# A change to a kernel

A Trainium2 kernel in raw Bass. Each change is traced through the code before it is run; then its result is given, and at the end why.

## The inputs

From the reference program:

~~~python
kernel_name = 'mk_adj_resnorm_d4_adj_r2_a3e782'
~~~

The reference program's inputs, by name, type and shape:

~~~text
x: float32 [64, 128, 128]
adj: float32 [128, 128]
L0_gnn_W1: float32 [256, 128]
L0_gnn_b1: float32 [256]
L0_gnn_g1: float32 [256]
L0_gnn_be1: float32 [256]
L0_gnn_W2: float32 [128, 256]
L0_gnn_b2: float32 [128]
L0_gnn_g2: float32 [128]
L0_gnn_be2: float32 [128]
L1_gnn_W1: float32 [128, 128]
L1_gnn_b1: float32 [128]
L1_gnn_W2: float32 [128, 128]
L1_gnn_b2: float32 [128]
L2_gnn_W_lin: float32 [128, 128]
L2_gnn_W_val: float32 [128, 128]
L2_gnn_a: float32 [4, 32]
L2_gnn_W_out: float32 [128, 128]
L2_gnn_src: int32 [256]
L2_gnn_dst: int32 [256]
L3_gnn_Wg0: float32 [128, 128]
L3_gnn_bg0: float32 [128]
L3_gnn_Wg1: float32 [128, 128]
L3_gnn_bg1: float32 [128]
L3_gnn_Wih: float32 [4, 512, 128]
L3_gnn_Whh: float32 [4, 512, 128]
L3_gnn_bih: float32 [4, 512]
L3_gnn_bhh: float32 [4, 512]
~~~

## The kernel

This version passes the check below. Parts that the changes do not touch are left out, as marked.

~~~python
from contextlib import ExitStack
import numpy as np
import concourse.bass as bass
from concourse import mybir
from concourse.alu_op_type import AluOpType as ALU
FP = mybir.dt.float32
ACT = mybir.ActivationFunctionType
AX = mybir.AxisListType
B, N, D = 64, 128, 128
HID = 256
E = 256
HEADS = 4
# ... lines 13 to 20 left out
COLS = ["b1a", "b1b", "g1a", "g1b", "be1a", "be1b", "b2", "g2", "be2", "l1b1", "l1b2", "bg0", "bg1", "att"]
# ... lines 22 to 27 left out
PROBES = 15
# ... lines 29 to 31 left out
TINY = 1e-30
# ... lines 33 to 48 left out
def build(nc, x, adj, adj_t, cols, mats, wih, whh, edges, out, stop=99):
    ctx = ExitStack()
    with ctx:
        def sb(name, *shape, dt=FP):
            return ctx.enter_context(nc.sbuf_tensor(name, [N, *shape], dt))
        def sem(name):
            return ctx.enter_context(nc.semaphore(name))
        bank = [ctx.enter_context(nc.psum_tensor(f"bank{k}", [128, 512], FP)) for k in range(8)]
        X = sb("X", B * D)
        H = sb("H", NC0 * B * N)
        V2 = H[:, 0:B * D]
        HT = H[:, B * D:2 * B * D]
        OT = sb("OT", B * N)
        adj_sb = sb("adj_sb", N)
        adjT_sb = sb("adjT_sb", N)
        col = sb("col", NCOL)
        mat = sb("mat", len(MATS) * 128)
        wih_sb = sb("wih_sb", SKIPS, 4 * D)
        whh_sb = sb("whh_sb", SKIPS, 4 * D)
        edge_i = sb("edge_i", 4, dt=mybir.dt.int32)
        identw = sb("identw", N + 2)
        ident = identw[:, 1:N + 1]
        above = identw[:, 0:N]
        ones = sb("ones", N)
        probe_idx = sb("probe_idx", PROBES)
        part_idx = sb("part_idx", 1)
        edge_idx = sb("edge_idx", E)
        head_mask = sb("head_mask", HEADS)
        sm = sb("sm", 64)
        AhT = sb("AhT", N)
# ... lines 79 to 91 stand in the diff
        rup = sb("rup", N)
        hot = sb("hot", N)
        zup = sb("zup", N)
        Z = sb("Z", N)
        gam = sb("gam", N)
        sg = sb("sg", 96)
        ZT = sb("ZT", N)
        U = sb("U", N)
        UT = sb("UT", N)
        buf = [[sb(f"buf{k}{h}", GW) for h in range(2)] for k in range(3)]
        feed = [sb(f"feed{h}", GW) for h in range(2)]
        wide = [sb(f"wide{h}", 2 * GW) for h in range(2)]
        st0 = sb("st0", NC0, G, 6)
        st1 = sb("st1", G, 6)
        stx = sb("stx", B, 6)
        mean = sb("mean", B)
        rstd = sb("rstd", B)
        lnt = sb("lnt", 4, B)
        bnp = sb("bnp", 16)
        b2b = sb("b2b", D)
# ... lines 112 to 119 stand in the diff
        both = sb("both", E)
        srcT = sb("srcT", 2, N)
        log_adj = sb("log_adj", E)
        same_f = sb("same_f", E)
        same_b = sb("same_b", E)
        far_f = sb("far_f", E)
        far_b = sb("far_b", E)
        a_blk = sb("a_blk", HEADS)
        le, pr, scf, scb = [OT[:, k * 2 * E:(k + 1) * 2 * E].rearrange("p (c e) -> p c e", c=2) for k in range(4)]
        logit, attn = [OT[:, k * 2 * E:(k + 1) * 2 * E].rearrange("p (c e) -> p c e", c=2) for k in (4, 5)]
        bsum = sb("bsum", 4 * SKIPS)
        gate = [OT[:, h * 4 * GW:(h + 1) * 4 * GW].rearrange("p (g c) -> p g c", g=4) for h in range(2)]
        cell = [OT[:, (8 + h) * GW:(9 + h) * GW] for h in range(2)]
        tcel = [OT[:, (10 + h) * GW:(11 + h) * GW] for h in range(2)]
        hprev = [OT[:, (12 + h) * GW:(13 + h) * GW] for h in range(2)]
        fc = [OT[:, (14 + h) * GW:(15 + h) * GW] for h in range(2)]
        s_adj, s_x, s_w, s_store = sem("adj_in"), sem("x_in"), sem("weights_in"), sem("stored")
        s_const = sem("constants_built")
# ... lines 138 to 144 stand in the diff
        a0 = stage_sems("l0a", "fed agg agg_copied hid hid_copied stats")
        c0 = stage_sems("l0c", "relu mm copied")
        d0 = stage_sems("l0d", "affine tr added")
        f1 = stage_sems("l1", "normed fed agg agg_copied hid hid_relu val val_copied res added")
        g2 = stage_sems("l2a", "normed fed tr tr_copied proj q_copied v_copied gath gath_copied lrelu logit logit_copied")
        h2 = stage_sems("l2b", "vals weighted agg agg_copied res added")
        k3 = stage_sems("l3a", "normed fed agg agg_copied lin lin_biased lin_relu agg2 agg2_copied lin2 lin2_biased lin2_relu")
        m3 = stage_sems("lstm", "gates gates_read cell tanh_cell h prod")
        o3 = stage_sems("out", "fed tr added normed")
        block = ctx.enter_context(nc.Block())
        def tile(t, g, k):
            return t[:, bass.ds(g * GW + k * D, D)]
        def group(t, g):
            return t[:, bass.ds(g * GW, GW)]
        def m(name):
            return mat[:, MAT[name]:MAT[name] + 128]
        def c(name):
            return col[:, COL[name]:COL[name] + 1]
        def sc(j):
# ... lines 164 to 170 stand in the diff
            LSTM.append((w, UNIT_B[w], pairs, done))
            done += pairs * 2 * w
        def win(w, b0, i):
            n = N // w
            return HT.rearrange("p (b t) -> p b t", t=N)[:, bass.ds(b0, UNIT_B[w]), i:i + (n - 1) * w + 1:w]
        def cut(t, w):
            n = UNIT_B[w] * (N // w)
            return t[:, 0:n].rearrange("p (b v) -> p b v", b=UNIT_B[w])
        @block.sync
        def _(sp):
            sp.dma_start(adj_sb[:, :], adj).then_inc(s_adj, 16)
            sp.dma_start(adjT_sb[:, :], adj_t).then_inc(s_adj, 16)
            for k in range(4):
                b0, b1 = k * B // 4, (k + 1) * B // 4
                sp.dma_start(X[:, b0 * D:b1 * D].rearrange("p (b d) -> p b d", d=D),
                             x[b0:b1].rearrange("b n d -> n b d")).then_inc(s_x, 16)
            sp.dma_start(col[:, :], cols).then_inc(s_w, 16)
            sp.dma_start(edge_i[:, :], edges).then_inc(s_w, 16)
            sp.dma_start(mat[:, :], mats).then_inc(s_w, 16)
            sp.dma_start(wih_sb[:, :, :], wih).then_inc(s_w, 16)
            sp.dma_start(whh_sb[:, :, :], whh).then_inc(s_w, 16)
            with sp.Fori(0, G) as g:
# ... lines 193 to 197 left out
        def _(pool):
            gp = nc.gpsimd
            gp.memset(identw[:, :], 0.0).then_inc(s_const, 1)
            gp.memset(ones[:, :], 1.0).then_inc(s_const, 1)
            gp.memset(head_mask[:, :], 1.0).then_inc(s_const, 1)
            pool.wait_ge(s_const, 3)
            gp.affine_select(out=identw[:, :], in_=identw[:, :], compare_op=ALU.not_equal, fill=1.0, base=1,
                             pattern=[[-1, N + 2]], channel_multiplier=1).then_inc(s_const, 1)
            gp.affine_select(out=head_mask[:, :], in_=head_mask[:, :], compare_op=ALU.is_ge, fill=0.0, base=0,
                             pattern=[[-DH, HEADS]], channel_multiplier=1).then_inc(s_const, 1)
            pool.wait_ge(s_const, 5)
            gp.affine_select(out=head_mask[:, :], in_=head_mask[:, :], compare_op=ALU.is_ge, fill=0.0, base=DH - 1,
                             pattern=[[DH, HEADS]], channel_multiplier=-1).then_inc(s_const, 1)
            gp.iota(probe_idx[:, :], pattern=[[1, PROBES]], base=1, channel_multiplier=0,
# ... lines 212 to 214 left out
            gp.iota(edge_idx[:, :], pattern=[[1, E]], base=0, channel_multiplier=0,
# ... lines 216 to 234 left out
            if stop > 2:
# ... lines 236 to 239 left out
                feeder(HT, None, o3["fed"], o3["tr"])
        CONSTS = 9
        @block.vector
        def _(dve):
# ... lines 244 to 246 left out
            def did(ins):
                n[0] += 1
                ins.then_inc(s_vec, 1)
                return n[0]
            def link(ins):
                dve.wait_ge(s_vec, did(ins))
            def from_pe():
                pes[0] += 1
                dve.wait_ge(s_pe, pes[0])
            def from_sqrt():
                sqs[0] += 1
                dve.wait_ge(s_sqr, sqs[0])
# ... lines 259 to 263 left out
            def dot(o, a, b, tmp):
                return v.scalar_tensor_tensor(out=tmp, in0=a, scalar=1.0, in1=b, op0=ALU.mult, op1=ALU.mult,
                                              accum_out=o)
            def axpy(o, a, s, b):
                return v.scalar_tensor_tensor(out=o, in0=a, scalar=s, in1=b, op0=ALU.mult, op1=ALU.add)
# ... lines 269 to 271 left out
            dve.wait_ge(s_vec, n[0])
            did(v.reduce_sum(sc(RS), adj_sb[:, :], AX.X))
            did(v.reduce_sum(sc(CS), adjT_sb[:, :], AX.X))
            link(dot(sc(DG), adj_sb[:, :], ident, scr[:, :]))
            link(v.tensor_tensor(sc(T0), sc(RS), sc(CS), ALU.add))
            link(v.tensor_tensor(sc(DEG), sc(T0), sc(DG), ALU.subtract))
            link(v.tensor_scalar(sc(DEG1), sc(DEG), 1.0, None, ALU.add))
            did(v.tensor_scalar(sm[:, POS:POS + 2], sm[:, DEG:DEG + 2], 0.0, None, ALU.is_gt))
            v.tensor_scalar(sm[:, DC:DC + 2], sm[:, DEG:DEG + 2], TINY, None, ALU.max).then_inc(s_sq, 1)
            from_sqrt()
            link(v.reciprocal(sm[:, DI:DI + 2], sm[:, SQ:SQ + 2]))
            link(v.tensor_tensor(sm[:, NT:NT + 2], sm[:, DI:DI + 2], sm[:, DI:DI + 2], ALU.mult))
            link(v.tensor_tensor(sm[:, NT:NT + 2], sm[:, NT:NT + 2], sm[:, DC:DC + 2], ALU.mult))
            link(v.tensor_scalar(sm[:, NT:NT + 2], sm[:, NT:NT + 2], -0.5, 1.5, ALU.mult, ALU.add))
            link(v.tensor_tensor(sm[:, DI:DI + 2], sm[:, DI:DI + 2], sm[:, NT:NT + 2], ALU.mult))
            link(v.tensor_tensor(sm[:, DI:DI + 2], sm[:, DI:DI + 2], sm[:, POS:POS + 2], ALU.mult))
            v.tensor_copy(QT[:, :], ident).then_inc(s_ask, 1)
            link(v.tensor_tensor(scr[:, :], adj_sb[:, :], adjT_sb[:, :], ALU.add))
            link(v.tensor_scalar(A[:, :], ident, sc(DEG), None, ALU.mult))
            link(axpy(A[:, :], scr[:, :], -0.5, A[:, :]))
            link(v.tensor_tensor(AhT[:, :], adjT_sb[:, :], ident, ALU.add))
            from_pe()
            link(v.scalar_tensor_tensor(out=AhT[:, :], in0=AhT[:, :], scalar=sc(DI1), in1=bank[0][:, N:2 * N],
# ... lines 295 to 330 stand in the diff
            link(v.tensor_copy(diag[:, :], bank[0][:, 0:N]))
            link(v.tensor_copy(off[:, 0:N], bank[0][:, N:2 * N]))
            link(v.memset(off[:, N:N + 1], 0.0))
            did(v.tensor_tensor(noff2[:, :], off[:, :], off[:, :], ALU.mult))
            did(absolute(scr[:, :], off[:, 0:N]))
            link(absolute(WB[:, :], off[:, 1:N + 1]))
            did(v.tensor_scalar(noff2[:, :], noff2[:, :], TINY, -1.0, ALU.max, ALU.mult))
            link(v.tensor_tensor(WB[:, :], WB[:, :], scr[:, :], ALU.add))
            did(v.tensor_tensor(VB[:, :], diag[:, :], WB[:, :], ALU.subtract))
            link(v.tensor_tensor(WB[:, :], diag[:, :], WB[:, :], ALU.add))
            did(v.tensor_reduce(sc(LO), VB[:, :], AX.X, ALU.min))
            link(v.tensor_reduce(sc(HI), WB[:, :], AX.X, ALU.max))
            link(v.tensor_tensor(sc(STEP), sc(HI), sc(LO), ALU.subtract))
            link(v.tensor_scalar(sc(STEP), sc(STEP), 1.0 / (PROBES + 1), None, ALU.mult))
            sh = shifted.rearrange("p (i w) -> p i w", w=PROBES)
            pv = pivots.rearrange("p (i w) -> p i w", w=PROBES)
            probe, cnt = sg[:, 64:64 + PROBES], sg[:, 80:80 + PROBES]
            for _ in range(PASSES):
                link(v.tensor_scalar(probe, probe_idx[:, :], sc(STEP), sc(LO), ALU.mult, ALU.add))
                link(v.tensor_tensor(sh, diag[:, :].unsqueeze(2).to_broadcast([N, N, PROBES]),
                                     probe.unsqueeze(1).to_broadcast([N, N, PROBES]), ALU.subtract))
                link(v.tensor_copy(pv[:, 0, :], sh[:, 0, :]))
                for i in range(1, N):
                    link(v.reciprocal(cnt, pv[:, i - 1, :]))
                    link(axpy(pv[:, i, :], cnt, noff2[:, i:i + 1], sh[:, i, :]))
                link(v.tensor_scalar(pivots, pivots, 0.0, None, ALU.is_lt))
                link(v.tensor_reduce(cnt, pivots.rearrange("p (i w) -> p w i", w=PROBES), AX.X, ALU.add))
                link(v.tensor_scalar(scr[:, 0:PROBES], cnt, part_idx[:, 0:1], 0.0, ALU.is_le, ALU.add,
                                     accum_out=sc(CNT)))
                link(axpy(sc(LO), sc(CNT), sc(STEP), sc(LO)))
                link(v.tensor_scalar(sc(STEP), sc(STEP), 1.0 / (PROBES + 1), None, ALU.mult))
            link(axpy(sc(LAM), sc(STEP), (PROBES + 1) / 2.0, sc(LO)))
            for rnd in range(2):
                link(v.tensor_scalar(scr[:, :], diag[:, :], sc(LAM), None, ALU.subtract))
                dn = did(v.tensor_copy(qdn[:, 0:1], scr[:, 0:1]))
                up = did(v.tensor_copy(qup[:, N - 1:N], scr[:, N - 1:N]))
                for i in range(1, N):
                    b = N - 1 - i
                    dve.wait_ge(s_vec, dn)
                    r_dn = did(v.reciprocal(rdn[:, i - 1:i], qdn[:, i - 1:i]))
                    dve.wait_ge(s_vec, up)
                    r_up = did(v.reciprocal(rup[:, b + 1:b + 2], qup[:, b + 1:b + 2]))
                    dve.wait_ge(s_vec, r_dn)
                    dn = did(axpy(qdn[:, i:i + 1], rdn[:, i - 1:i], noff2[:, i:i + 1], scr[:, i:i + 1]))
                    dve.wait_ge(s_vec, r_up)
                    up = did(axpy(qup[:, b:b + 1], rup[:, b + 1:b + 2], noff2[:, b + 1:b + 2], scr[:, b:b + 1]))
                dve.wait_ge(s_vec, up)
                link(v.tensor_tensor(gam[:, :], qdn[:, :], qup[:, :], ALU.add))
                link(v.tensor_tensor(gam[:, :], gam[:, :], scr[:, :], ALU.subtract))
# ... lines 380 to 383 left out
                link(axpy(hot[:, :], qdn[:, :], 1e-6, hot[:, :]))
                link(v.tensor_reduce(sc(MX), hot[:, :], AX.X, ALU.min))
                link(v.tensor_scalar(hot[:, :], hot[:, :], sc(MX), None, ALU.is_equal))
                did(dot(sc(GAMR), gam[:, :], hot[:, :], scr[:, :]))
                did(v.scalar_tensor_tensor(out=rdn[:, 0:N - 1], in0=off[:, 1:N], scalar=-1.0, in1=rdn[:, 0:N - 1],
                                           op0=ALU.mult, op1=ALU.mult))
                did(v.memset(rdn[:, N - 1:N], 0.0))
                did(v.scalar_tensor_tensor(out=rup[:, 1:N], in0=off[:, 1:N], scalar=-1.0, in1=rup[:, 1:N],
# ... lines 392 to 396 left out
                link(v.tensor_tensor(Z[:, :], Z[:, :], hot[:, :], ALU.subtract))
                link(dot(sc(N2), Z[:, :], Z[:, :], scr[:, :]))
                link(v.reciprocal(sc(CNT), sc(N2)))
                if rnd == 0:
                    link(axpy(sc(LAM), sc(GAMR), sc(CNT), sc(LAM)))
            v.tensor_copy(sc(NRM2), sc(N2)).then_inc(s_sq, 1)
            link(v.tensor_reduce(sg[:, 0:8], scr[:, :].rearrange("p (a b) -> p a b", b=CUT), AX.X, ALU.add))
# ... lines 404 to 407 left out
            link(v.tensor_tensor(left, sg[:, 12:13], sg[:, 13:14], ALU.is_gt))
            link(v.tensor_tensor(left2, sg[:, 8:12:2], sg[:, 9:12:2], ALU.is_gt))
            from_sqrt()
            link(v.tensor_scalar(sc(TWOS), sc(TWOS), 0.5, None, ALU.mult))
            link(v.reciprocal(sc(CNT), sc(TWOS)))
# ... lines 413 to 416 left out
            link(v.tensor_scalar(half, off[:, CUT:last:CUT], 0.0, 0.5, ALU.is_ge, ALU.subtract))
# ... lines 418 to 420 left out
            link(v.tensor_tensor(half, half, off[:, CUT:last:CUT], ALU.mult))
# ... lines 422 to 424 left out
            absolute(sc(LABS), sc(LAM)).then_inc(s_ask, 1)
            from_pe()
            link(v.tensor_reduce(sc(LMAX), bank[0][:, 0:N], AX.X, ALU.max))
            link(v.tensor_scalar(kept, kept, sc(LMAX), None, ALU.is_gt))
            low, mid, top = sg[:, 44:46], sg[:, 48:50], sg[:, 52:53]
            link(v.tensor_tensor(low, sg[:, 28:33:4], sg[:, 30:35:4], ALU.subtract))
            link(v.tensor_tensor(low, low, left2, ALU.mult))
            link(v.tensor_tensor(low, low, sg[:, 30:35:4], ALU.add))
            link(v.tensor_tensor(mid, sg[:, 29:34:4], low, ALU.subtract))
            link(v.tensor_tensor(mid, mid, sg[:, 37:42:4], ALU.mult))
            link(v.tensor_tensor(mid, mid, low, ALU.add))
            link(v.tensor_tensor(top, mid[:, 0:1], mid[:, 1:2], ALU.subtract))
            link(axpy(top, top, left, mid[:, 1:2]))
            link(v.tensor_tensor(sg[:, 53:54], sg[:, 31:32], top, ALU.subtract))
            link(axpy(top, sg[:, 53:54], sg[:, 39:40], top))
            link(v.tensor_scalar(top, top, 0.0, 0.5, ALU.is_le, ALU.subtract))
            link(v.tensor_scalar(top, top, 2.0, None, ALU.mult))
            v.tensor_scalar(Z[:, :], Z[:, :], top, None, ALU.mult).then_inc(s_ask, 1)
            from_pe()
            v.tensor_copy(ZT[:, :], bank[0][:, 0:N]).then_inc(s_ask, 1)
            from_pe()
            link(v.tensor_copy(U[:, :], bank[0][:, 0:N]))
            link(v.tensor_copy(UT[:, :], bank[0][:, N:2 * N]))
            dve.wait_ge(s_w, 5 * 16)
            did(v.tensor_tensor(bsum[:, :], col[:, BIH:BHH], col[:, BHH:NCOL], ALU.add))
            did(v.tensor_scalar(a_blk[:, :], head_mask[:, :], c("att"), None, ALU.mult))
            link(v.tensor_copy(ef[:, 0:4], edge_i[:, :]))
            did(v.tensor_scalar(ef[:, 4:5], ef[:, 0:1], float(E), part_idx[:, 0:1], ALU.mult, ALU.add))
# ... lines 453 to 464 stand in the diff
            from_pe()
            link(v.tensor_copy(seg[:, :], bank[0][:, 0:E]))
            did(v.tensor_scalar(src_hot[:, :], seg[:, :], part_idx[:, 0:1], None, ALU.is_equal))
            link(v.tensor_scalar(dst_hot[:, :], bank[1][:, 0:E], part_idx[:, 0:1], None, ALU.is_equal))
            v.tensor_tensor(both[:, :], src_hot[:, :], dst_hot[:, :], ALU.add).then_inc(s_ask, 1)
            did(v.tensor_tensor(same_f[:, 1:E], seg[:, 1:E], seg[:, 0:E - 1], ALU.is_equal))
            did(v.memset(same_f[:, 0:1], 0.0))
            did(v.tensor_tensor(same_b[:, 0:E - 1], seg[:, 1:E], seg[:, 0:E - 1], ALU.is_equal))
            link(v.memset(same_b[:, E - 1:E], 0.0))
            did(v.tensor_scalar(far_f[:, :], same_f[:, :], 1.0, FAR, ALU.subtract, ALU.mult))
            link(v.tensor_scalar(far_b[:, :], same_b[:, :], 1.0, FAR, ALU.subtract, ALU.mult))
# ... lines 476 to 482 stand in the diff
            def finish_norm():
                me, mo, qe, qo = stx[:, :, 1], stx[:, :, 4], stx[:, :, 2], stx[:, :, 5]
                did(v.tensor_tensor(lnt[:, 0, :], me, mo, ALU.subtract))
                did(v.tensor_tensor(mean[:, :], me, mo, ALU.add))
                link(v.tensor_tensor(lnt[:, 1, :], qe, qo, ALU.add))
                did(v.tensor_tensor(lnt[:, 0, :], lnt[:, 0, :], lnt[:, 0, :], ALU.mult))
                did(v.tensor_scalar(mean[:, :], mean[:, :], 0.5, None, ALU.mult))
                link(v.tensor_scalar(lnt[:, 1, :], lnt[:, 1, :], 1.0 / D, EPS, ALU.mult, ALU.add))
                axpy(lnt[:, 2, :], lnt[:, 0, :], 0.25, lnt[:, 1, :]).then_inc(s_acta, 1)
                from_act()
                link(v.reciprocal(rstd[:, :], lnt[:, 3, :]))
            def finish_batch(stats, k, gamma, beta, width):
                for j, st in enumerate(stats):
                    link(v.bn_aggr(bnp[:, 8 + 2 * j:10 + 2 * j], st))
                mv = bnp[:, 8:8 + 2 * width].rearrange("p (j t) -> p j t", t=2)
                v.tensor_scalar(bnp[:, 12:12 + width], mv[:, :, 1], EPS, None, ALU.add).then_inc(s_acta, 1)
                from_act()
                link(v.reciprocal(bnp[:, 12:12 + width], bnp[:, 14:14 + width]))
                link(v.tensor_tensor(bnp[:, k:k + width], gamma, bnp[:, 12:12 + width], ALU.mult))
                link(v.tensor_tensor(bnp[:, 12:12 + width], mv[:, :, 0], bnp[:, k:k + width], ALU.mult))
                v.tensor_tensor(bnp[:, k + width:k + 2 * width], beta, bnp[:, 12:12 + width],
                                ALU.subtract).then_inc(s_acta, 1)
            def normalise(g, signal):
                for k in range(TPG):
                    b = g * TPG + k
                    ins = v.tensor_scalar(tile(X, g, k), tile(X, g, k), mean[:, bass.ds(b, 1)],
                                          rstd[:, bass.ds(b, 1)], ALU.subtract, ALU.mult)
# ... lines 510 to 516 left out
            def step(s, par):
# ... lines 518 to 523 left out
                if on(s, 2):
                    g = s - 2
                    dve.wait_ge(a0["hid_copied"], 2 * g + 2)
                    for j in range(NC0):
                        ins = v.bn_stats(st0[:, j, bass.ds(g, 1), :], H[:, bass.ds(g * GW + j * B * N, GW)])
# ... lines 529 to 533 left out
            def step(s, par):
                if on(s, 1):
# ... lines 536 to 538 left out
                    v.tensor_scalar(group(OT, g), bank[q][:, :], c("b2"), None, ALU.add).then_inc(c0["copied"], 1)
                    dve.wait_ge(c0["copied"], g + 1)
                    v.bn_stats(st1[:, bass.ds(g, 1), :], group(OT, g)).then_inc(s_vec, 1)
# ... lines 542 to 544 left out
            dve.wait_ge(s_vec, n[0])
# ... lines 546 to 557 left out
            def step(s, par):
                if on(s, 0):
                    normalise(s, f1["normed"])
                if on(s, 3):
# ... lines 562 to 566 left out
                    v.tensor_tensor(buf[2][q][:, :].rearrange("p (b d) -> p b d", d=D),
                                    bank[4][:, :].rearrange("p (b d) -> p b d", d=D),
                                    b2b[:, :].unsqueeze(1).to_broadcast([N, TPG, D]),
# ... lines 570 to 604 left out
            v.memset(sg[:, 94:95], 0.0).then_inc(s_ask, 1)
            from_pe()
            for k in range(2):
                did(v.tensor_tensor(le[:, k, :], bank[k][:, 0:E], log_adj[:, :], ALU.add))
            dve.wait_ge(s_vec, n[0])
# ... lines 610 to 612 left out
            dve.wait_ge(s_vec, n[0])
            link(v.tensor_tensor(scf[:, :, :], scf[:, :, :], scb[:, :, :], ALU.max))
            v.tensor_tensor(le[:, :, :], le[:, :, :], scf[:, :, :], ALU.subtract).then_inc(s_acta, 1)
# ... lines 616 to 619 left out
            dve.wait_ge(s_vec, n[0])
            link(v.tensor_tensor(scf[:, :, :], scf[:, :, :], scb[:, :, :], ALU.add))
            link(v.tensor_tensor(scf[:, :, :], scf[:, :, :], pr[:, :, :], ALU.subtract))
            link(v.reciprocal(scb[:, :, :], scf[:, :, :]))
            v.tensor_tensor(pr[:, :, :], pr[:, :, :], scb[:, :, :], ALU.mult).then_inc(s_ask, 1)
            from_pe()
            for k in range(2):
                link(v.tensor_copy(attn[:, k, :], bank[2 + k][:, 0:B * HEADS]))
            def step(s, par):
                if on(s, 0):
# ... lines 630 to 633 left out
                    for k in range(2):
                        ins = v.tensor_tensor(
                            wide[par][:, k * GW:(k + 1) * GW].rearrange("p (h d) -> p h d", d=DH),
                            bank[k][:, :].rearrange("p (h d) -> p h d", d=DH),
                            attn[:, k, bass.ds(g * TPG * HEADS, TPG * HEADS)].unsqueeze(2).to_broadcast(
# ... lines 639 to 649 left out
            def biased(dst, src, bias):
                return v.tensor_tensor(dst.rearrange("p (b d) -> p b d", d=D), src.rearrange("p (b d) -> p b d", d=D),
                                       bias[:, :].unsqueeze(1).to_broadcast([N, TPG, D]), ALU.add)
            def step(s, par):
# ... lines 654 to 661 left out
                if on(s, 4):
                    g = s - 4
                    dve.wait_ge(k3["lin2"], g + 1)
                    biased(group(HT, g), bank[3][:, :], B1T).then_inc(k3["lin2_biased"], 1)
            steps(dve, step, 4)
            for w, nb, pairs, first in LSTM:
                def body(pair):
                    for i in range(w):
# ... lines 670 to 680 left out
                        for h in range(2):
# ... lines 682 to 684 left out
                            dst = cut(hprev[h], w) if i < w - 1 else win(w, (pair * 2 + h) * nb, w - 1)
                            v.tensor_tensor(dst, gt[3], cut(tcel[h], w), ALU.mult).then_inc(m3["h"], 1)
                prods = sum(p * 2 * (x - 1) for x, _, p, _ in LSTM if x < w)
                cut2 = lambda t, w: [cut(t[:, j, :], w) for j in range(4)]
                body(0)
                with dve.Fori(1, pairs) as pair:
                    body(pair)
            def step(s, par):
                if on(s, 0):
                    add_and_stats(s, bank[par][:, :], o3["tr"], o3["added"])
            steps(dve, step, 0)
            link(v.memset(sg[:, 95:96], 0.0))
            finish_norm()
            with dve.Fori(0, G) as g:
                normalise(g, o3["normed"])
        @block.scalar
        def _(act):
            a = nc.scalar
            asked = [0]
            def ask():
                asked[0] += 1
                act.wait_ge(s_acta, asked[0])
            act.wait_ge(s_sq, 1)
            a.activation(sm[:, SQ:SQ + 2], sm[:, DC:DC + 2], ACT.Sqrt).then_inc(s_sqr, 1)
# ... lines 709 to 714 stand in the diff
                if on(s, 1):
                    g = s - 1
                    q = (par - 1) % 2
                    for j in range(NC0):
                        act.wait_ge(a0["hid"], g + 1)
                        a.activation(H[:, bass.ds(g * GW + j * B * N, GW)], bank[2 + 2 * q + j][:, :], ACT.Identity,
                                     bias=col[:, COL["b1a"] + j:COL["b1a"] + j + 1]).then_inc(a0["hid_copied"], 1)
            steps(act, step, 1)
            ask()
            a.activation(bnp[:, 14:16], bnp[:, 12:14], ACT.Sqrt).then_inc(s_act, 1)
            ask()
            def step(s, par):
                if on(s, 0):
                    g = s
                    for j in range(NC0):
                        hj = H[:, bass.ds(g * GW + j * B * N, GW)]
                        ins = a.activation(hj, hj, ACT.Relu, scale=bnp[:, j:j + 1], bias=bnp[:, 2 + j:3 + j])
                    ins.then_inc(c0["relu"], 1)
            steps(act, step, 1)
            ask()
            a.activation(bnp[:, 14:15], bnp[:, 12:13], ACT.Sqrt).then_inc(s_act, 1)
            ask()
            def step(s, par):
                if on(s, 0):
# ... lines 739 to 741 left out
                    a.activation(buf[0][par][:, :], group(OT, g), ACT.Identity, scale=bnp[:, 4:5],
                                 bias=bnp[:, 5:6]).then_inc(d0["affine"], 1)
            steps(act, step, 1)
            def norm_sqrt():
                ask()
# ... lines 747 to 750 left out
            def step(s, par):
                if on(s, 1):
# ... lines 753 to 757 left out
                    a.activation(buf[0][q][:, :], bank[0][:, :], ACT.Copy).then_inc(f1["agg_copied"], 1)
# ... lines 759 to 769 left out
            def step(s, par):
                if on(s, 1):
# ... lines 772 to 776 left out
                    a.activation(buf[0][q][:, :], bank[0][:, :], ACT.Copy).then_inc(g2["tr_copied"], 1)
                if on(s, 2):
                    g = s - 2
                    act.wait_ge(g2["proj"], g + 1)
                    a.activation(group(V2, g), bank[2][:, :], ACT.Copy).then_inc(g2["v_copied"], 1)
                if on(s, 3):
# ... lines 783 to 787 left out
                    for k in range(2):
                        ins = a.activation(wide[q][:, k * GW:(k + 1) * GW], bank[3 + k][:, :], ACT.Copy)
                    ins.then_inc(g2["gath_copied"], 1)
            steps(act, step, 4)
            ask()
            a.activation(pr[:, :, :], le[:, :, :], ACT.Exp).then_inc(s_act, 1)
            def step(s, par):
                if on(s, 1):
# ... lines 796 to 800 left out
                    a.activation(buf[0][q][:, :], bank[2][:, :], ACT.Copy).then_inc(h2["agg_copied"], 1)
# ... lines 802 to 805 left out
            def step(s, par):
                if on(s, 1):
# ... lines 808 to 812 left out
                    a.activation(buf[0][q][:, :], bank[0][:, :], ACT.Copy).then_inc(k3["agg_copied"], 1)
# ... lines 814 to 817 left out
                if on(s, 3):
# ... lines 819 to 823 left out
                    a.activation(buf[2][q][:, :], bank[2][:, :], ACT.Copy).then_inc(k3["agg2_copied"], 1)
                if on(s, 4):
                    g = s - 4
                    act.wait_ge(k3["lin2_biased"], g + 1)
                    a.activation(group(HT, g), group(HT, g), ACT.Relu).then_inc(k3["lin2_relu"], 1)
# ... lines 829 to 835 left out
                            if not (fresh and i == 0 and w == 1):
                                act.wait_ge(m3["h"], u - 1)
                            for j in (0, 2, 3) if i == 0 else (0, 2, 1, 3):
                                ins = a.activation(cut(gate[h][:, j, :], w), cut(bank[4 * h + j], w), GATE_FN[j],
                                                   bias=bsum[:, 4 * (w - 1) + j:4 * (w - 1) + j + 1])
                            ins.then_inc(m3["gates_read"], 1)
                        for h in range(2):
                            u = pair * 2 * w + first + 2 * i + h
                            act.wait_ge(m3["cell"], u + 1)
                            a.activation(cut(tcel[h], w), cut(cell[h], w), ACT.Tanh).then_inc(m3["tanh_cell"], 1)
                body(0, True)
                with act.Fori(1, pairs) as pair:
                    body(pair, False)
            norm_sqrt()
        @block.tensor
        def _(pe):
            t = nc.tensor
            asked = [0]
            def ask():
                asked[0] += 1
                pe.wait_ge(s_ask, asked[0])
            def spread(dst, column, sel):
# ... lines 858 to 880 stand in the diff
            t.matmul(bank[0][:, 0:N], QT[:, :], ZT[:, :], start=True, stop=True)
# ... lines 882 to 892 stand in the diff
                         start=(k == 0), stop=(k == 1))
            for k in range(2):
                ins = t.matmul(bank[1][:, 0:E], ef[:, 2 + k:3 + k].to_broadcast([N, N]), perm[:, k, :],
                               start=(k == 0), stop=(k == 1))
            ins.then_inc(s_pe, 1)
            ask()
            turn(bank[1][:, 0:N], src_hot[:, 0:N])
# ... lines 900 to 906 stand in the diff
                    g = s
                    if since(g, 2):
                        pe.wait_ge(a0["agg_copied"], g - 1)
                    pe.wait_ge(a0["fed"], g + 1)
                    for k in range(TPG):
                        ins = t.matmul(bank[par][:, k * N:(k + 1) * N], feed[par][:, k * D:(k + 1) * D], AhT[:, :],
                                       start=True, stop=True)
                    ins.then_inc(a0["agg"], 1)
                if on(s, 1):
                    g = s - 1
                    q = (par - 1) % 2
                    pe.wait_ge(a0["agg_copied"], g + 1)
                    if since(g, 2):
                        pe.wait_ge(a0["hid_copied"], 2 * (g - 1))
                    for j in range(NC0):
                        ins = t.matmul(bank[2 + 2 * q + j][:, :], mat[:, j * 128:(j + 1) * 128], buf[0][q][:, :],
                                       start=True, stop=True)
                    ins.then_inc(a0["hid"], 1)
            steps(pe, step, 1)
            pe.wait_ge(a0["agg_copied"], G)
            def step(s, par):
                if on(s, 1):
# ... lines 929 to 933 left out
                    for j in range(NC0):
                        ins = t.matmul(bank[q][:, :], mat[:, MAT["w2a"] + j * 128:MAT["w2a"] + (j + 1) * 128],
                                       H[:, bass.ds(g * GW + j * B * N, GW)], start=(j == 0), stop=(j == NC0 - 1))
# ... lines 937 to 987 left out
            def step(s, par):
# ... lines 989 to 1008 left out
                if on(s, 3):
# ... lines 1010 to 1014 left out
                    for k in range(TPG):
                        ins = t.matmul(bank[3 + k // 2][:, (k % 2) * E:(k % 2 + 1) * E],
                                       buf[1][q][:, k * D:(k + 1) * D], both[:, :], start=True, stop=True)
                    ins.then_inc(g2["gath"], 1)
                if on(s, 4):
# ... lines 1020 to 1023 left out
                    for k in range(TPG):
                        for ch in range(2):
                            lo = (ch * TPG + k) * HEADS
                            ins = t.matmul(bank[7][:, lo:lo + HEADS],
                                           wide[par][:, k * E + ch * N:k * E + (ch + 1) * N], a_blk[:, :],
# ... lines 1029 to 1031 left out
            ask()
# ... lines 1033 to 1035 left out
            ins.then_inc(s_pe, 1)
            ask()
# ... lines 1038 to 1040 left out
            ins.then_inc(s_pe, 1)
            def step(s, par):
                if on(s, 0):
# ... lines 1044 to 1046 left out
                    for k in range(2):
                        ins = t.matmul(bank[k][:, :], dst_hot[:, k * N:(k + 1) * N], group(V2, g),
# ... lines 1049 to 1160 left out
def layout(**a):
    a = {k: np.asarray(v) for k, v in a.items()}
    g = {k: a["L0_gnn_" + k] for k in ("W1", "b1", "g1", "be1", "W2", "b2", "g2", "be2")}
    vec = [g["b1"].reshape(2, 128), g["g1"].reshape(2, 128), g["be1"].reshape(2, 128),
# ... lines 1165 to 1181 left out
~~~

## The check

Each version is built for the chip and then run in the instruction-level simulator with its race detector on. The run must end, and the outputs must be finite and agree with the reference within bounds. A version can fail by a data race, a semaphore race, a deadlock, NaN or inf, wrong values, a read of memory that it has not written, or a refusal by the build. The simulator fills memory that was never written with NaN and refuses most reads of bytes that still belong to an earlier tile.

## Change 1, to the kernel above

~~~diff
--- before.py
+++ after.py
@@ -79,13 +79,17 @@
         A = sb("A", N)
         QT = sb("QT", N)
         VB = sb("VB", N)
+        VV = [VB, sb("VC", N)]
+        WW = sb("WW", N)
+        rowb = sb("rowb", N)
         WB = sb("WB", N)
         scr = sb("scr", N)
+        scr2 = sb("scr2", N)
         diag = sb("diag", N)
         off = sb("off", N + 1)
         noff2 = sb("noff2", N + 1)
-        shifted = OT[:, 0:N * PROBES]
-        pivots = OT[:, N * PROBES:2 * N * PROBES]
+        shifted = H[:, 0:N * PROBES]
+        pivots = H[:, N * PROBES:2 * N * PROBES]
         qdn = sb("qdn", N)
         qup = sb("qup", N)
         rdn = sb("rdn", N)
@@ -112,8 +116,8 @@
         B0 = sb("B0", D)
         B1T = sb("B1T", N)
         ef = sb("ef", 16)
-        key_row = sb("key_row", E)
-        perm = sb("perm", 2, E)
+        key_row = HT[:, 0:E]
+        perm = HT[:, E:3 * E].rearrange("p (c e) -> p c e", c=2)
         seg = sb("seg", E)
         src_hot = sb("src_hot", E)
         dst_hot = sb("dst_hot", E)
@@ -138,7 +142,9 @@
         s_vec = sem("vector_done")
         s_sq, s_sqr = sem("sqrt_asked"), sem("sqrt_done")
         s_pe, s_ask = sem("tensor_done"), sem("tensor_asked")
-        s_row = sem("a_updated")
+        s_row, s_rowc = sem("a_updated"), sem("row_copied")
+        s_spread = sem("row_spread")
+        s_vcol, s_vq, s_qt = sem("vcol_ready"), sem("v_qt_done"), sem("qt_updated")
         s_act, s_acta = sem("act_done"), sem("act_asked")
         def stage_sems(prefix, names):
             return {n: sem(f"{prefix}_{n}") for n in names.split()}
@@ -164,7 +170,9 @@
             return sm[:, j:j + 1]
         RS, CS, DG, T0, DEG, DEG1, DC, DC1, POS, POS1, _, _, SQ, SQ1, DI, DI1, NT, NT1 = range(18)
         SIG, NRM2, SGN, LIVE, DEN, NEGC, PCOL, KDOT, VCOL, WCOL, NV, NW, TWOS = range(20, 33)
+        TT, NCV1, BETA = range(33, 36)
         LO, HI, STEP, LAM, CNT, GAMR, N2, MX, LABS, LMAX, ROWS = range(36, 47)
+        FIRST_COPY = 20
         LSTM, done = [], 0
         for w in range(1, SKIPS + 1):
             pairs = B // UNIT_B[w] // 2
@@ -295,36 +303,74 @@
                                         op0=ALU.mult, op1=ALU.mult))
             v.scalar_tensor_tensor(out=A[:, :], in0=A[:, :], scalar=sc(DI), in1=bank[0][:, 0:N],
                                    op0=ALU.mult, op1=ALU.mult).then_inc(s_row, 1)
+            def need(count):
+                dve.wait_ge(s_vec, count)
+            from_pe()
+            need(did(v.tensor_copy(VV[0][:, 1:N], bank[0][:, 1:N])))
+            assert n[0] == FIRST_COPY, n[0]
+            sig = did(dot(sc(SIG), VV[0][:, 2:N], VV[0][:, 2:N], scr[:, 2:N]))
+            need(sig)
+            axpy(sc(NRM2), VV[0][:, 1:2], VV[0][:, 1:2], sc(SIG)).then_inc(s_sq, 1)
+            dot(sc(PCOL), A[:, 1:N], VV[0][:, 1:N], scr[:, 1:N]).then_inc(s_ask, 1)
             for k in range(N - 2):
-                J = slice(k + 1, N)
-                a1 = VB[:, k + 1:k + 2]
+                J, J1 = slice(k + 1, N), slice(k + 2, N)
+                vv, vn = VV[k % 2], VV[(k + 1) % 2]
+                a1 = vv[:, k + 1:k + 2]
+                need(sig)
+                did(v.tensor_scalar(sc(SGN), a1, 0.0, 0.5, ALU.is_ge, ALU.subtract))
+                need(did(v.tensor_scalar(sc(LIVE), sc(SIG), 0.0, None, ALU.is_gt)))
+                from_sqrt()
+                v1 = did(axpy(a1, sc(TWOS), sc(SGN), a1))
+                t = did(v.tensor_tensor(sc(TT), sc(TWOS), sc(SGN), ALU.mult))
+                need(v1)
+                den = did(v.scalar_tensor_tensor(out=sc(DEN), in0=a1, scalar=a1, in1=sc(SIG), op0=ALU.mult,
+                                                 op1=ALU.add))
+                dot(sc(VCOL), vv[:, J], identw[:, k + 2:N + 1], scr2[:, J]).then_inc(s_vcol, 1)
+                need(den)
+                need(did(v.tensor_scalar(sc(DEN), sc(DEN), TINY, -0.5, ALU.max, ALU.mult)))
+                need(did(v.reciprocal(sc(NEGC), sc(DEN))))
                 from_pe()
-                link(v.tensor_copy(VB[:, J], bank[0][:, J]))
-                link(dot(sc(SIG), VB[:, k + 2:N], VB[:, k + 2:N], scr[:, k + 2:N]))
-                axpy(sc(NRM2), a1, a1, sc(SIG)).then_inc(s_sq, 1)
-                v.tensor_scalar(sc(SGN), a1, 0.0, 0.5, ALU.is_ge, ALU.subtract)
-                link(v.tensor_scalar(sc(LIVE), sc(SIG), 0.0, None, ALU.is_gt))
-                from_sqrt()
-                link(axpy(a1, sc(TWOS), sc(SGN), a1))
-                dot(sc(VCOL), VB[:, J], identw[:, k + 2:N + 1], WB[:, J])
-                v.scalar_tensor_tensor(out=sc(DEN), in0=a1, scalar=a1, in1=sc(SIG), op0=ALU.mult, op1=ALU.add)
-                dot(sc(PCOL), A[:, J], VB[:, J], scr[:, J]).then_inc(s_ask, 1)
-                dve.wait_ge(s_ask, 1 + k + 1)
-                link(v.tensor_scalar(sc(DEN), sc(DEN), TINY, -0.5, ALU.max, ALU.mult))
-                link(v.reciprocal(sc(NEGC), sc(DEN)))
-                link(v.tensor_tensor(sc(NEGC), sc(NEGC), sc(LIVE), ALU.mult))
-                v.tensor_tensor(sc(NV), sc(VCOL), sc(NEGC), ALU.mult)
-                from_pe()
-                link(dot(sc(KDOT), bank[1][:, J], VB[:, J], scr[:, J]))
-                link(v.tensor_scalar(sc(KDOT), sc(KDOT), sc(NEGC), 0.5, ALU.mult, ALU.mult))
-                axpy(WB[:, J], VB[:, J], sc(KDOT), bank[1][:, J])
-                link(axpy(sc(WCOL), sc(VCOL), sc(KDOT), sc(PCOL)))
-                link(v.tensor_tensor(sc(NW), sc(WCOL), sc(NEGC), ALU.mult))
-                link(axpy(A[:, J], WB[:, J], sc(NV), A[:, J]))
-                axpy(A[:, J], VB[:, J], sc(NW), A[:, J]).then_inc(s_row, 1)
-                from_pe()
-                axpy(QT[:, :], bank[2][:, 0:N], sc(NV), QT[:, :]).then_inc(s_row, 1)
-                dve.wait_ge(s_row, 1 + 2 * (k + 1))
+                dve.wait_ge(s_rowc, k + 1)
+                p = did(axpy(WB[:, J], rowb[:, J], sc(TT), bank[1][:, J]))
+                negc = did(v.tensor_tensor(sc(NEGC), sc(NEGC), sc(LIVE), ALU.mult))
+                need(p)
+                kdot = did(dot(sc(KDOT), vv[:, J], WB[:, J], scr[:, J]))
+                wcol = did(dot(sc(WCOL), WB[:, J], identw[:, k + 2:N + 1], scr2[:, J]))
+                need(negc)
+                ncv = did(v.tensor_tensor(sc(NCV1), a1, sc(NEGC), ALU.mult))
+                need(kdot)
+                kap = did(v.tensor_tensor(sc(KDOT), sc(KDOT), sc(NEGC), ALU.mult))
+                need(wcol)
+                nw = did(v.tensor_tensor(sc(NW), sc(WCOL), sc(NEGC), ALU.mult))
+                need(kap)
+                beta = did(axpy(sc(BETA), a1, sc(KDOT), WB[:, k + 1:k + 2]))
+                if k < N - 3:
+                    y = did(axpy(vn[:, J1], WB[:, J1], sc(NCV1), rowb[:, J1]))
+                need(beta)
+                beta = did(v.tensor_tensor(sc(BETA), sc(BETA), sc(NEGC), ALU.mult))
+                wb = did(axpy(WW[:, J], vv[:, J], sc(KDOT), WB[:, J]))
+                dve.wait_ge(s_vcol, k + 1)
+                nv = did(v.tensor_tensor(sc(NV), sc(VCOL), sc(NEGC), ALU.mult))
+                need(beta)
+                if k < N - 3:
+                    b1 = vn[:, k + 2:k + 3]
+                    x = did(axpy(vn[:, J1], vv[:, J1], sc(BETA), vn[:, J1]))
+                    upd = did(axpy(A[:, J], vv[:, J], sc(NW), A[:, J]))
+                    need(x)
+                    sig = did(dot(sc(SIG), vn[:, k + 3:N], vn[:, k + 3:N], scr[:, k + 3:N]))
+                    need(upd)
+                    axpy(A[:, J], WW[:, J], sc(NV), A[:, J]).then_inc(s_row, 1)
+                    need(sig)
+                    axpy(sc(NRM2), b1, b1, sc(SIG)).then_inc(s_sq, 1)
+                    dve.wait_ge(s_row, k + 2)
+                    dot(sc(PCOL), A[:, J1], vn[:, J1], scr[:, J1]).then_inc(s_ask, 1)
+                else:
+                    need(did(axpy(A[:, J], vv[:, J], sc(NW), A[:, J])))
+                    axpy(A[:, J], WW[:, J], sc(NV), A[:, J]).then_inc(s_row, 1)
+                dve.wait_ge(s_vq, k + 1)
+                axpy(QT[:, :], bank[2][:, 0:N], sc(NV), QT[:, :]).then_inc(s_qt, 1)
+            dve.wait_ge(s_row, N - 1)
+            dve.wait_ge(s_qt, N - 2)
             v.tensor_tensor(VB[:, :], A[:, :], ident, ALU.mult)
             v.tensor_tensor(WB[:, :], A[:, :], above, ALU.mult).then_inc(s_ask, 1)
             from_pe()
@@ -453,12 +499,12 @@
             link(v.tensor_scalar(ef[:, 5:6], ef[:, 1:2], float(E), part_idx[:, 0:1], ALU.mult, ALU.add))
             v.tensor_scalar(ef[:, 5:6], ef[:, 5:6], 128.0, None, ALU.add).then_inc(s_ask, 1)
             from_pe()
-            link(v.tensor_copy(key_row[:, :], bank[0][:, 0:E]))
+            link(v.tensor_copy(key_row, bank[0][:, 0:E]))
             did(v.tensor_copy(b2b[:, :], bank[1][:, 0:D]))
             did(v.tensor_scalar(B0[:, :], bank[1][:, D:2 * D], sc(RS), None, ALU.mult))
             did(v.tensor_scalar(B1T[:, :], bank[1][:, 2 * D:3 * D], c("bg1"), None, ALU.mult))
             for k in range(2):
-                link(v.tensor_scalar(both[:, :], key_row[:, :], ef[:, 4 + k:5 + k], 0.0, ALU.is_lt, ALU.add,
+                link(v.tensor_scalar(both[:, :], key_row, ef[:, 4 + k:5 + k], 0.0, ALU.is_lt, ALU.add,
                                      accum_out=ef[:, 6 + k:7 + k]))
             v.tensor_scalar(perm[:, 0, :], edge_idx[:, :], ef[:, 6:7], None, ALU.is_equal)
             v.tensor_scalar(perm[:, 1, :], edge_idx[:, :], ef[:, 7:8], None, ALU.is_equal).then_inc(s_ask, 1)
@@ -476,7 +522,7 @@
             from_pe()
             did(v.tensor_copy(srcT[:, 0, :], bank[1][:, 0:N]))
             did(v.tensor_copy(srcT[:, 1, :], bank[1][:, N:2 * N]))
-            v.tensor_tensor(key_row[:, :], bank[0][:, 0:E], dst_hot[:, :], ALU.mult).then_inc(s_ask, 1)
+            v.tensor_tensor(key_row, bank[0][:, 0:E], dst_hot[:, :], ALU.mult).then_inc(s_ask, 1)
             from_pe()
             v.tensor_scalar(log_adj[:, :], bank[0][:, 0:E], 1e-8, None, ALU.add).then_inc(s_acta, 1)
             from_act()
@@ -709,6 +755,11 @@
             for k in range(N - 1):
                 act.wait_ge(s_sq, k + 2)
                 a.activation(sc(TWOS), sc(NRM2), ACT.Sqrt, scale=4.0).then_inc(s_sqr, 1)
+                if k < N - 2:
+                    act.wait_ge(s_spread, k + 1)
+                    if k:
+                        act.wait_ge(s_row, k + 1)
+                    a.activation(rowb[:, k + 1:N], bank[0][:, k + 1:N], ACT.Copy).then_inc(s_rowc, 1)
             ask()
             a.activation(log_adj[:, :], log_adj[:, :], ACT.Ln).then_inc(s_act, 1)
             def step(s, par):
@@ -858,23 +909,33 @@
                 return t.matmul(dst, column.to_broadcast([N, N]), sel, start=True, stop=True)
             def turn(dst, src):
                 return t.transpose(dst, src, ident)
-            ask()
-            spread(bank[0][:, 0:N], sc(DI), ident)
-            spread(bank[0][:, N:2 * N], sc(DI1), ident).then_inc(s_pe, 1)
+            def turn_col(dst, column):
+                return t.transpose(dst, column.to_broadcast([N, N]), ident)
+            ask()
+            turn_col(bank[0][:, 0:N], sc(DI))
+            turn_col(bank[0][:, N:2 * N], sc(DI1)).then_inc(s_pe, 1)
+            pe.wait_ge(s_row, 1)
+            spread(bank[0][:, 1:N], identw[:, 1:2], A[:, 1:N]).then_inc(s_pe, 1)
             for k in range(N - 2):
                 J = slice(k + 1, N)
-                pe.wait_ge(s_row, 1 if k == 0 else 2 * k)
-                spread(bank[0][:, J], identw[:, k + 1:k + 2], A[:, J]).then_inc(s_pe, 1)
+                pe.wait_ge(s_row, k + 1)
+                if k:
+                    pe.wait_ge(s_rowc, k)
+                else:
+                    pe.wait_ge(s_vec, FIRST_COPY)
+                spread(bank[0][:, J], identw[:, k + 2:k + 3], A[:, J]).then_inc(s_spread, 1)
                 ask()
-                spread(bank[1][:, J], sc(PCOL), identw[:, k + 2:N + 1]).then_inc(s_pe, 1)
+                turn_col(bank[1][:, 0:N], sc(PCOL)).then_inc(s_pe, 1)
+                pe.wait_ge(s_vcol, k + 1)
                 if k:
-                    pe.wait_ge(s_row, 1 + 2 * k)
-                spread(bank[2][:, 0:N], sc(VCOL), QT[:, :]).then_inc(s_pe, 1)
+                    pe.wait_ge(s_qt, k)
+                spread(bank[2][:, 0:N], sc(VCOL), QT[:, :]).then_inc(s_vq, 1)
+            pe.wait_ge(s_row, N - 1)
             ask()
             t.matmul(bank[0][:, 0:N], ones[:, :], VB[:, :], start=True, stop=True)
             t.matmul(bank[0][:, N:2 * N], ones[:, :], WB[:, :], start=True, stop=True).then_inc(s_pe, 1)
             ask()
-            spread(bank[0][:, 0:N], sc(LABS), ident).then_inc(s_pe, 1)
+            turn_col(bank[0][:, 0:N], sc(LABS)).then_inc(s_pe, 1)
             ask()
             turn(bank[0][:, 0:N], Z[:, :]).then_inc(s_pe, 1)
             ask()
@@ -882,11 +943,11 @@
             t.matmul(bank[0][:, N:2 * N], ZT[:, :], QT[:, :], start=True, stop=True).then_inc(s_pe, 1)
             ask()
             pe.wait_ge(s_w, 5 * 16)
-            spread(bank[0][:, 0:N], ef[:, 4:5], ident)
-            spread(bank[0][:, N:2 * N], ef[:, 5:6], ident)
-            spread(bank[1][:, 0:N], c("l1b2"), ident)
-            spread(bank[1][:, N:2 * N], c("bg0"), ident)
-            spread(bank[1][:, 2 * N:3 * N], sc(RS), ident).then_inc(s_pe, 1)
+            turn_col(bank[0][:, 0:N], ef[:, 4:5])
+            turn_col(bank[0][:, N:2 * N], ef[:, 5:6])
+            turn_col(bank[1][:, 0:N], c("l1b2"))
+            turn_col(bank[1][:, N:2 * N], c("bg0"))
+            turn_col(bank[1][:, 2 * N:3 * N], sc(RS)).then_inc(s_pe, 1)
             ask()
             for k in range(2):
                 t.matmul(bank[0][:, 0:E], ef[:, k:k + 1].to_broadcast([N, N]), perm[:, k, :],
@@ -900,7 +961,7 @@
             turn(bank[1][:, N:2 * N], src_hot[:, N:2 * N])
             t.matmul(bank[0][:, 0:E], adj_sb[:, :], src_hot[:, :], start=True, stop=True).then_inc(s_pe, 1)
             ask()
-            t.matmul(bank[0][:, 0:E], ones[:, :], key_row[:, :], start=True, stop=True).then_inc(s_pe, 1)
+            t.matmul(bank[0][:, 0:E], ones[:, :], key_row, start=True, stop=True).then_inc(s_pe, 1)
             pe.wait_ge(s_acta, 1)
             def step(s, par):
                 if on(s, 0):
~~~

### Trace

1. The hunks in order.
   - Buffers: `VC`, `WW`, `rowb` and `scr2` are added. `shifted`/`pivots` move from `OT` to `H`.
   - `key_row` and `perm` become views of `HT`.
   - Semaphores: `s_rowc`, `s_spread`, `s_vcol`, `s_vq` and `s_qt` are added.
   - Scalars 33..35 (`TT`, `NCV1`, `BETA`) and `FIRST_COPY = 20` are added.
   - VectorE: the Householder loop is rewritten with lookahead. `key_row[:, :]` becomes `key_row`.
   - ScalarE: copies bank 0 to `rowb` each trip.
   - TensorE: `turn_col` replaces `spread(.., ident)`, and the loop over banks 0, 1 and 2 is rewritten.

2. Space and names. The four new tiles take 4 x 512 = 2048 bytes per partition, while `key_row` and `perm` give back 1024 + 2048, so the total shrinks. `range(33, 36)` sits between 32 (`TWOS`) and 36 (`LO`) without overlap. `shifted` and `pivots` end at column 3840 of `H`. `HT` starts at 8192, so the views there do not meet them. Layer 0 writes `H` only after `pe.wait_ge(s_acta, 1)`, which follows the last `key_row` matmul. Closed.

3. Does `assert n[0] == FIRST_COPY` hold? The printed `did`/`link` calls from `RS` to `AhT` number 18: three, then `T0`, `DEG`, `DEG1`, `POS`, six for `DI`/`NT`, `scr`, two for `A`, two for `AhT`. The new copy makes 19, so one `did` must lie in lines 269 to 271. These are followed by `dve.wait_ge(s_vec, n[0])`, which fits one earlier `did`. The deciding line is left out, and nothing printed contradicts 20.

4. Is `turn_col` legal and equal to the old form? It computes `in.T @ identity` with a broadcast column, so out[i, j] = col[j], the same as `spread(.., ident)`. Input and output are both fp32, which the Trainium skill's PSUM page allows for transposes. Closed.

5. Can the semaphore counts stall?
   - `s_row`: 1, then k + 2 after trip k, ending at 127 = N - 1. TensorE waits k + 1 in trip k, and N - 1 at the end.
   - `s_sq`: 1 for `DC`, 2 before the loop, then one per trip k = 0..124, giving 127. The later `NRM2` copy gives 128. ScalarE waits k + 2 for k = 0..126, the last being 128.
   - `s_spread`, `s_rowc`, `s_vcol`, `s_vq` and `s_qt` each rise once per trip, reach 126, and are waited at k or k + 1.
   - `s_ask` for `PCOL`: one before the loop plus 125 in it, against 126 asks.

   In trip 0 TensorE passes `s_row >= 1` and `s_vec >= 20`, ScalarE copies, and VectorE proceeds. No cycle appears.

6. Bank 0: can TensorE overwrite what ScalarE reads? Trip k + 1 waits `s_rowc >= k + 1`, so no. Bank 1: its next write needs the `PCOL` ask, which follows `need(p)`. Bank 2: its next write needs `s_qt`. These hold for trips 0 and 60 alike.

7. Does `rowb` or `A` race? ScalarE overwrites `rowb` after `s_row >= k + 1`. That increment follows `need(beta)`, whose second `beta` comes after `y`, the last reader. VectorE rewrites `A` after `s_rowc`, hence after TensorE's spread read it. `VCOL` is rewritten only after `s_vq`. Closed by those waits.

8. Same-engine dependencies. The VectorE page warns that issue order alone leaves a read after write unsafe. `NV` and `WW` are read after `need(x)`/`need(upd)`, and both counts lie beyond `nv` and `wb`. `TT` is read after `need(den)`, whose count lies beyond `t`. `PCOL` reads the new `A` after `dve.wait_ge(s_row, k + 2)`. Closed.

9. Arithmetic of the lookahead row. With p = A v = A x + TT * A[:, k+1], `WB = rowb * TT + bank[1]` is p over J, given symmetry. The next row k + 1 should be rowb + c v[k+1] p + c (p[k+1] + kap v[k+1]) v. `NCV1` and `BETA` supply exactly these coefficients. Correct.

10. Arithmetic of the update of `A`. The old code took `WCOL = VCOL * KDOT + PCOL`, with `PCOL` a full column holding A[p, J].v for every partition p, row k included. The new code has `wcol = did(dot(sc(WCOL), WB[:, J], identw[:, k + 2:N + 1], scr2[:, J]))`. Is row k still updated? `affine_select` puts a one at `identw[p, p + 1]`, so the slice pairs column j in k+1..N-1 with partition j alone. For p = k no column matches, so `WCOL[k] = 0` and `NW[k] = 0`. `VCOL` uses the same slice, so `NV[k] = 0` as well.

11. Does some other instruction update row k? In trip k `A` is written by `axpy(A[:, J], vv[:, J], sc(NW), ..)` and `axpy(A[:, J], WW[:, J], sc(NV), ..)`, both scaled by zero on partition k.
   - Trip 0: row 0 keeps `A[0, 1:128]` unreflected, where the old code made A[0, 1] equal to ∓norm.
   - Trip 60: row 60 is updated through trip 59 and then frozen before its own reflection.
   - Trip 125: row 125 likewise keeps A[125, 126] unreflected.

   Later trips update still fewer rows, so none returns to it.

12. Is A[k, k+1] used? After the loop stands `v.tensor_tensor(WB[:, :], A[:, :], above, ALU.mult)` with `above = identw[:, 0:N]`, a one at j = p + 1. That picks A[k, k+1] from row k. `ones` times `WB` then gives bank 0 columns N..2N, copied to `off`. So `off[k + 1]` holds the first component of the unreduced row instead of its signed norm. For a row with several nonzeros these differ; when that component is zero, `off` wrongly becomes zero.

13. What follows? `QT` still carries the reflections, while `diag` and `off` describe another tridiagonal matrix. `noff2`, the probes, `LAM`, `Z` and its sign rules all rest on `off`. `U` and `UT` come from `Z` and `QT`, so they are not eigenvectors of the Laplacian. The uses of `U` lie in left-out lines, but the whole solve exists to produce it. The values should stay finite: `noff2` is clamped by `TINY`, and the solver's inputs are ordinary numbers. An accidental zero pivot remains a lesser possibility of NaN.

14. Weighing: synchronisation, space and counts trace cleanly, with only the count of 20 resting on an unseen line. The masked `WCOL` loses row k's update on every schedule and corrupts the off-diagonal. The forecast is a finished run with finite but wrong outputs.

Verdict before the run: it gives wrong values (chance of passing: 8 in 100).

### Result

The version produced NaN or inf.

~~~text
NonfiniteError: rdn has 1 nonfinite elements, 0.78125%
~~~

## Trying a fix

Steps 10 to 12 found it: `WCOL[k]` is zero, so `off` takes unreflected entries. The 1 nonfinite element of `rdn`, 0.78125% of a 128-partition column, is likely one `qdn` pivot of exactly zero, which step 13 left as a lesser possibility.

~~~diff
--- before.py
+++ after.py
@@ -329,4 +329,5 @@
                 need(den)
                 need(did(v.tensor_scalar(sc(DEN), sc(DEN), TINY, -0.5, ALU.max, ALU.mult)))
+                did(v.tensor_scalar(WB[:, k:k + 1], sc(DEN), -1.0, None, ALU.mult))
                 need(did(v.reciprocal(sc(NEGC), sc(DEN))))
                 from_pe()
@@ -336,5 +337,5 @@
                 need(p)
                 kdot = did(dot(sc(KDOT), vv[:, J], WB[:, J], scr[:, J]))
-                wcol = did(dot(sc(WCOL), WB[:, J], identw[:, k + 2:N + 1], scr2[:, J]))
+                wcol = did(dot(sc(WCOL), WB[:, k:N], identw[:, k + 1:N + 1], scr2[:, k:N]))
                 need(negc)
                 ncv = did(v.tensor_tensor(sc(NCV1), a1, sc(NEGC), ALU.mult))
~~~

Row k of `A` over `J` is x, and x.v is half of v.v, which is minus the scaled `DEN`. Placed in `WB[:, k]`, it makes `NW[k]` minus one, so row k becomes its signed norm; active rows keep their value. `need(p)` covers the new write, and the one extra count per trip falls after `FIRST_COPY`. Rounding in the lookahead row, or a later fault that the NaN hid, remains the risk. Chance of passing: 85 in 100.

The patched version passed the check.

The run confirms that row k's lost update was enough to cause the failure; it does not show that a pivot was exactly zero, nor which one, and the patched version was not run on a chip. The patch cures the fault and keeps the lookahead, for one more VectorE write per trip. "it makes `NW[k]` minus one" holds only for a live reflection: with `LIVE` 0, `NW[k]` is 0. The reciprocals of `qdn`, `qup` and `pv` still have no floor.

## Why change 1 failed

The rule comes from the code: `off` needs the reflected A[k, k+1]. Before the change `WCOL` was `VCOL * KDOT + PCOL`, and the full column `PCOL` protected row k, where `VCOL` is 0. A dot masked to `J` has no such term.

Where the raw entry is zero, `noff2` falls to -1e-30 and rows 0 to k decouple from the rest; for k = 0 row 0 stands alone. `LAM` can then equal its diagonal entry exactly, leaving `scr` and the pivot zero. `TINY` guards `noff2`, not the pivot. This last step is likely, since no run names it.

The lost update is plain arithmetic, so a chip would build the same wrong tridiagonal matrix; whether it meets the same zero was not run.

The trace in hindsight. Steps 10 to 12 reached the defect; step 13 and the ranking in step 14 went wrong. Step 13 says "The values should stay finite: `noff2` is clamped by `TINY`" and calls an accidental zero pivot "a lesser possibility".

It assumed without checking that the clamp protects the reciprocal. The printed code shows otherwise: `v.reciprocal(rdn[:, i - 1:i], qdn[:, i - 1:i])` has no floor on `qdn`, whose first column is `scr[:, 0:1]`, that is `diag` minus `LAM`. Step 12 had already noted that `off` "wrongly becomes zero", and that should have been carried into the recurrence. A nonfinite intermediate is met before any output comparison, so NaN or inf belonged above wrong values.

Step 3's count stands: the run reached `rdn`, so the build had passed `assert n[0] == FIRST_COPY, n[0]`. The patched version passed, so no second fault was hidden from this check.

To carry over. When a rewrite replaces a full column by a masked dot, check which partitions lose their update and who reads them later. Then follow the wrong value into each unguarded reciprocal before forecasting finite results.
